# A change to a kernel

A Trainium2 kernel in raw Bass. Each change is traced through the code before it is run; then its result is given, and at the end why.

## The inputs

From the reference program:

~~~python
kernel_name = 'mk_dlrm_tower_d1_rec_r8_0ac960'
~~~

The reference program's inputs, by name, type and shape:

~~~text
dense_ctx: float32 [512, 16]
ids: int32 [512, 39]
tbl_0: float32 [125000, 16]
tbl_1: float32 [1250, 16]
tbl_2: float32 [12500, 16]
tbl_3: float32 [1000, 16]
tbl_4: float32 [1250, 16]
tbl_5: float32 [1250, 16]
tbl_6: float32 [1000, 16]
tbl_7: float32 [1000, 16]
tbl_8: float32 [12500, 16]
tbl_9: float32 [1000, 16]
tbl_10: float32 [12500, 16]
tbl_11: float32 [12500, 16]
tbl_12: float32 [125000, 16]
tbl_13: float32 [12500, 16]
tbl_14: float32 [1250, 16]
tbl_15: float32 [125000, 16]
tbl_16: float32 [12500, 16]
tbl_17: float32 [1000, 16]
tbl_18: float32 [12500, 16]
tbl_19: float32 [125000, 16]
tbl_20: float32 [1000, 16]
tbl_21: float32 [12500, 16]
tbl_22: float32 [12500, 16]
tbl_23: float32 [1250, 16]
tbl_24: float32 [125000, 16]
tbl_25: float32 [12500, 16]
tbl_26: float32 [1000, 16]
tbl_27: float32 [1000, 16]
tbl_28: float32 [12500, 16]
tbl_29: float32 [1250, 16]
tbl_30: float32 [1250, 16]
tbl_31: float32 [125000, 16]
tbl_32: float32 [1000, 16]
tbl_33: float32 [125000, 16]
tbl_34: float32 [12500, 16]
tbl_35: float32 [125000, 16]
tbl_36: float32 [1250, 16]
tbl_37: float32 [1000, 16]
tbl_38: float32 [125000, 16]
W_top1: float32 [272, 512]
b_top1: float32 [512]
W_top2: float32 [512, 256]
b_top2: float32 [256]
W_top3: float32 [256, 1]
L0_rec_w0: float32 [39, 39, 128]
L0_rec_w1: float32 [39, 64, 128]
L0_rec_w2: float32 [39, 64, 128]
L0_rec_b0: float32 [128]
L0_rec_b1: float32 [128]
L0_rec_b2: float32 [128]
~~~

## The kernel

This version passes the check below.

~~~python
import concourse.bass as bass
from concourse import mybir
from contextlib import ExitStack
BATCH, FIELDS, DIM = 512, 39, 16
PART = 128
OUT = 128
KEEP = OUT // 2
SUB = 32
N = DIM * SUB
CHUNKS = BATCH // SUB
BODY = 4
LOOPS = CHUNKS // BODY
BY = PART // SUB
GATHERS = -(-FIELDS // BY)
ROT = FIELDS // 2 + 1
ROT_PER_TILE = PART // FIELDS
T0 = -(-ROT // ROT_PER_TILE)
ROWS0 = ROT_PER_TILE * FIELDS
LAST0 = (ROT - (T0 - 1) * ROT_PER_TILE) * FIELDS
T1 = -(-FIELDS // 2)
WRAP = 2 * GATHERS
GT = 2
G0 = -(-T0 // GT)
G1 = T1 // GT
SPLIT = {0: (1,), 1: (2, 5, 8), 2: (2, 5, 8)}
WHOLE_CHUNK = G0 + 2 * G1 - sum(map(len, SPLIT.values()))
SPLIT_CHUNK = sum(map(len, SPLIT.values()))
WHOLE_SLOTS = 4
RAW_SLOTS = 2
PART_SLOTS = 4
LAG = 2
SECTION = 4
SECTIONS = T1 // SECTION
STORES = 5
H1, H2, DENSE = 512, 256, 16
def tower(nc, A, fields, out):
    fp32, fp32r, i32 = mybir.dt.float32, mybir.dt.float32r, mybir.dt.int32
    ALU, ACT = mybir.AluOpType, mybir.ActivationFunctionType
    RELU = ACT.Relu
    with ExitStack() as ctx:
        def sb(name, shape, dt=fp32):
            return ctx.enter_context(nc.sbuf_tensor(name, shape, dt))
        def bank(name):
            return ctx.enter_context(nc.psum_tensor(name, [PART, N], fp32))
        def sem(name):
            return ctx.enter_context(nc.semaphore(name))
        w0 = sb("w0", [PART, T0, OUT])
        w1 = sb("w1", [PART, T1, OUT])
        w2 = sb("w2", [PART, T1, OUT])
        w_high = sb("w_high", [PART, GT * SPLIT_CHUNK + 2, OUT], fp32r)
        w_low = sb("w_low", [PART, GT * SPLIT_CHUNK + 2, OUT], fp32r)
        wt3 = sb("wt3", [PART, H2 // PART])
        bias = sb("bias", [PART, 3])
        bt1 = sb("bt1", [PART, H1 // PART])
        bt2 = sb("bt2", [PART, H2 // PART])
        ident = sb("ident", [PART, PART])
        ids_all = sb("ids_all", [PART, CHUNKS, GATHERS], i32)
        base = sb("base", [PART, GATHERS], i32)
        rows_all = sb("rows_all", [PART, CHUNKS, GATHERS], i32)
        idx = sb("idx", [PART, GATHERS], i32)
        emb = sb("emb", [PART, GATHERS * DIM])
        xt = sb("xt", [PART, 2, PART])
        rot = sb("rot", [ROWS0, T0, N])
        rep = sb("rep", [ROWS0, N])
        bc = sb("bc", [PART, T1, N])
        whole = sb("whole", [PART, WHOLE_SLOTS, GT, N])
        raw = sb("raw", [PART, RAW_SLOTS, GT, N])
        high = sb("high", [PART, PART_SLOTS, GT, N], fp32r)
        low = sb("low", [PART, PART_SLOTS, GT, N], fp32r)
        stack_raw = sb("stack_raw", [PART, N])
        stack = sb("stack", [PART, N], fp32r)
        direct = [sb(f"direct{n}", [PART, 2, N]) for n in range(2)]
        halves = [sb(f"sum{n}", [PART, 2, n * SUB]) for n in (8, 4, 2)]
        logits = sb("logits", [PART, 2, BATCH])
        dense = sb("dense", [PART, BATCH // PART, DENSE])
        denseT = sb("denseT", [DENSE, BATCH])
        w0_rev = whole[:, 0:2].rearrange("p a b n -> p (a b n)")[:, 0:T0 * OUT].rearrange("p (t s) -> p t s", s=OUT)
        wt1 = bc[:, 0:2, :]
        wt1_dense = bc[0:DENSE, 2, :]
        wt2 = bc[:, 3:5, :].rearrange("p a (b n) -> p (a b) n", n=H2)
        h1 = whole[:, 0:2].rearrange("p a b n -> p (a b) n")
        h2 = whole[:, 2]
        y = whole[0:1, 3, 0]
        z = [bank(f"z{n}") for n in range(3)]
        xk = [bank(f"xk{n}") for n in range(2)]
        tp = bank("tp")
        top = [bank(f"top{n}") for n in range(2)]
        h1_banks = (top[0], top[1], tp, z[0])
        ids_in = sem("ids_in")
        w0_in = sem("w0_in")
        w12_in = sem("w12_in")
        small_in = sem("small_in")
        top_in = sem("top_in")
        ident_zero = sem("ident_zero")
        ident_ready = sem("ident_ready")
        w0_ready = sem("w0_ready")
        idx_ready = sem("idx_ready")
        gathered = sem("gathered")
        transposed = sem("transposed")
        xt_ready = sem("xt_ready")
        stored = sem("stored")
        rot_free = sem("rot_free")
        bc_free = sem("bc_free")
        rot_first = sem("rot_first")
        rot_rest = sem("rot_rest")
        bc_in = [sem(f"bc_in{n}") for n in range(SECTIONS)]
        whole_ready = sem("whole_ready")
        whole_free = sem("whole_free")
        raw_ready = sem("raw_ready")
        high_ready = sem("high_ready")
        low_ready = sem("low_ready")
        parts_free = sem("parts_free")
        stack_ready = sem("stack_ready")
        stack_high = sem("stack_high")
        stack_low = sem("stack_low")
        stack_free = sem("stack_free")
        w_split = sem("w_split")
        sp_step = sem("sp_step")
        z_read = [sem(f"z_read{n}") for n in range(3)]
        x_ready = [sem(f"x_ready{n}") for n in range(2)]
        direct_free = sem("direct_free")
        summed = sem("summed")
        dense_t = sem("dense_t")
        dense_ready = sem("dense_ready")
        h1_done = sem("h1_done")
        h1_ready = sem("h1_ready")
        h2_done = sem("h2_done")
        h2_ready = sem("h2_ready")
        y_done = sem("y_done")
        y_ready = sem("y_ready")
        written = sem("written")
        pool_step = sem("pool_step")
        block = ctx.enter_context(nc.Block())
        CHUNK_ROWS = (FIELDS + WRAP) * N
        STEP = [(1, g) for g in range(G1)] + [(0, g) for g in range(G0)] + [(2, g) for g in range(G1)]
        def is_split(layer, g):
            return g in SPLIT[layer]
        def number(layer, g, final):
            kind = is_split(layer, g)
            n = sum(is_split(*x) == kind for x in STEP[:STEP.index((layer, g))])
            first = sum(is_split(0, h) == kind for h in range(G0))
            return n + (0 if final and layer == 2 else first)
        def whole_at(c, layer, g, final=False):
            return c * WHOLE_CHUNK + number(layer, g, final)
        def split_at(c, layer, g, final=False):
            return c * SPLIT_CHUNK + number(layer, g, final)
        S0 = len(SPLIT[0])
        SPLIT_GROUPS = [x for x in STEP if is_split(*x)]
        PARTS_AT = {x: GT * n for n, x in enumerate(SPLIT_GROUPS)}
        FIRST_WHOLE = next(g for g in range(G0) if not is_split(0, g))
        def split_before(c):
            return c * SPLIT_CHUNK + (S0 + len(SPLIT[1]))
        ROWS = (ROWS0, PART, PART)
        HEAD = 1
        HEAD2 = 1
        split_weights = [(GT * n + u, (w0, w1, w2)[layer], GT * g + u)
                         for n, (layer, g) in enumerate(SPLIT_GROUPS) for u in range(GT)]
        split_weights += [(GT * SPLIT_CHUNK + n, w, T1 - 1) for n, w in enumerate((w1, w2))]
        @block.sync
        def _(sp):
            sp.dma_start(ids_all[:, :, :], A["ids"]).then_inc(ids_in, 16)
            sp.dma_start(base[:, :], A["base"]).then_inc(ids_in, 16)
            full = (T0 - 1) * ROWS0
            for src, dst in ((A["w0_fwd"], w0), (A["w0_rev"], w0_rev)):
                sp.dma_start(dst[0:ROWS0, 0:T0 - 1, :], src[0:full, :].rearrange("(t p) s -> p t s", p=ROWS0)).then_inc(w0_in, 16)
                sp.dma_start(dst[0:LAST0, T0 - 1, :], src[full:full + LAST0, :]).then_inc(w0_in, 16)
            for name, dst in (("L0_rec_w1", w1), ("L0_rec_w2", w2)):
                flat = A[name].rearrange("h k s -> (h k) s")
                body = (T1 - 1) * PART
                sp.dma_start(dst[:, 0:T1 - 1, :], flat[0:body, :].rearrange("(t p) s -> p t s", p=PART)).then_inc(w12_in, 16)
                for part in range(2):
                    sp.dma_start(dst[part * KEEP:(part + 1) * KEEP, T1 - 1, :], flat[body:body + KEEP, :]).then_inc(w12_in, 16)
            def load_rotations(at):
                for r in range(ROT_PER_TILE):
                    src = bass.AP(fields.tensor, at, [[N, FIELDS], [1, N]])
                    sp.dma_start(rep[r * FIELDS:(r + 1) * FIELDS, :], src).then_inc(rot_first, 16)
                for first, last, arrived in ((0, GT, rot_first), (GT, T0, rot_rest)):
                    for r in range(ROT_PER_TILE):
                        tiles = len(range(r + first * ROT_PER_TILE, min(ROT, last * ROT_PER_TILE), ROT_PER_TILE))
                        src = bass.AP(fields.tensor, at + (first * ROT_PER_TILE + r) * N, [[N, FIELDS], [ROT_PER_TILE * N, tiles], [1, N]])
                        sp.dma_start(rot[r * FIELDS:(r + 1) * FIELDS, first:first + tiles, :], src).then_inc(arrived, 16)
            def load_broadcasts(at, c):
                for n in range(SECTIONS):
                    sp.wait_ge(bc_free, c * SECTIONS + (n + 1))
                    for parity in range(2):
                        first = 2 * SECTION * n + parity
                        tiles = len(range(first, min(FIELDS, 2 * SECTION * (n + 1)), 2))
                        src = bass.AP(fields.tensor, at + first * N, [[0, KEEP], [2 * N, tiles], [1, N]])
                        sp.dma_start(bc[parity * KEEP:(parity + 1) * KEEP, SECTION * n:SECTION * n + tiles, :], src).then_inc(bc_in[n], 16)
                src = bass.AP(fields.tensor, at + (FIELDS - 1) * N, [[0, KEEP], [1, N]])
                sp.dma_start(bc[KEEP:PART, T1 - 1, :], src).then_inc(bc_in[SECTIONS - 1], 16)
            def body(i, last):
                for q in range(BODY):
                    c = i * BODY + q
                    load_broadcasts((i * BODY + q) * CHUNK_ROWS, c)
                    if q < BODY - 1 or not last:
                        sp.wait_ge(stored, (c + 2) * (16 * STORES))
                        sp.sem_inc(sp_step, 1)
                        sp.wait_ge(rot_free, c + 1)
                        sp.sem_inc(sp_step, 1)
                        load_rotations((c + 1) * CHUNK_ROWS)
            sp.wait_ge(stored, 16 * STORES)
            load_rotations(0)
            with sp.Fori(0, LOOPS - 1) as i:
                body(i, False)
            body(LOOPS - 1, True)
            sp.wait_ge(bc_free, (CHUNKS + 1) * SECTIONS)
            sp.dma_start(wt1[:, :, :], A["W_top1"][0:2 * OUT, :].rearrange("(t p) n -> p t n", p=PART)).then_inc(top_in, 16)
            sp.dma_start(wt1_dense[:, :], A["W_top1"][2 * OUT:2 * OUT + DENSE, :]).then_inc(top_in, 16)
            sp.dma_start(wt2[:, :, :], A["W_top2"].rearrange("(t p) n -> p t n", p=PART)).then_inc(top_in, 16)
            sp.wait_ge(y_ready, 1)
            sp.dma_start(out.rearrange("(a b) c -> a (b c)", a=1), y).then_inc(written, 16)
            sp.wait_ge(written, 16)
        @block.gpsimd
        def _(pool):
            pool.memset(ident[:, :], 0.0).then_inc(ident_zero, 1)
            pool.wait_ge(ident_zero, 1)
            pool.affine_select(out=ident[:, :], in_=ident[:, :], compare_op=ALU.not_equal, fill=1.0,
                               base=0, pattern=[[-1, PART]], channel_multiplier=1).then_inc(ident_ready, 1)
            pool.wait_ge(ids_in, 32)
            pool.tensor_tensor(rows_all[:, :, :], ids_all[:, :, :], base[:, None, :].to_broadcast([PART, CHUNKS, GATHERS]), ALU.add).then_inc(idx_ready, 1)
            def gather():
                for j in range(GATHERS):
                    pool.indirect_dma_start(emb[:, j * DIM:(j + 1) * DIM], None, A["tables"],
                                            bass.IndirectOffsetOnAxis(idx[:, j:j + 1], 0)).then_inc(gathered, 16)
            for c in range(2):
                pool.wait_ge(idx_ready, c + 1)
                if c:
                    pool.wait_ge(transposed, c)
                pool.tensor_copy(idx[:, :], rows_all[:, c, :]).then_inc(idx_ready, 1)
                pool.wait_ge(idx_ready, c + 2)
                gather()
            def body(i, last):
                for q in range(BODY):
                    c = i * BODY + q
                    if not (last and q >= BODY - 2):
                        pool.wait_ge(transposed, c + 2)
                        pool.sem_inc(pool_step, 1)
                        pool.tensor_copy(idx[:, :], rows_all[:, c + 2, :]).then_inc(idx_ready, 1)
                        pool.wait_ge(idx_ready, c + 4)
                        pool.sem_inc(pool_step, 1)
                        gather()
                    for layer in range(3):
                        pool.wait_ge(z_read[layer], c + 2)
                    src = direct[q % 2]
                    width = DIM
                    for n, dst in enumerate(halves + [logits[:, :, bass.ds(c * SUB, SUB)]]):
                        width //= 2
                        pool.wait_ge(summed, c * 4 + (n + 1))
                        if n == 1:
                            pool.sem_inc(direct_free, 1)
                        dst = dst[:, :, :]
                        pool.tensor_tensor(dst, src[:, :, 0:width * SUB], src[:, :, width * SUB:2 * width * SUB], ALU.add).then_inc(summed, 1)
                        src = dst
            pool.sem_inc(summed, 1)
            with pool.Fori(0, LOOPS - 1) as i:
                body(i, False)
            body(LOOPS - 1, True)
        @block.scalar
        def _(act):
            for layer in range(3):
                act.dma_start(bias[:, layer:layer + 1], A[f"L0_rec_b{layer}"].rearrange("(s a) -> s a", a=1)).then_inc(small_in, 16)
            act.dma_start(dense[:, :, :], A["dense_ctx"].rearrange("(j p) c -> p j c", p=PART)).then_inc(small_in, 16)
            with nc.allow_non_contiguous_dma(reason="small columns"):
                act.dma_start(wt3[:, :], A["W_top3"].rearrange("(t p) n -> p (t n)", p=PART)).then_inc(top_in, 16)
                act.dma_start(bt1[:, :], A["b_top1"].rearrange("(t p) -> p t", p=PART)).then_inc(top_in, 16)
                act.dma_start(bt2[:, :], A["b_top2"].rearrange("(t p) -> p t", p=PART)).then_inc(top_in, 16)
            def store(c, first=False):
                act.wait_ge(transposed, c + 1)
                if not first:
                    act.wait_ge(stored, c * (16 * STORES))
                head = PART // DIM
                rest = (GATHERS - head) * DIM
                act.activation(xt[:, 0, :], tp[:, 0:PART], ACT.Copy).then_inc(xt_ready, 1)
                act.activation(xt[0:rest, 1, :], tp[0:rest, PART:2 * PART], ACT.Copy).then_inc(xt_ready, 1)
                act.wait_ge(xt_ready, c * 2 + 2)
                at = c * CHUNK_ROWS
                turns = GATHERS * N
                for to, parts in ((0, BY), (FIELDS * N, 2)):
                    act.dma_start(bass.AP(fields.tensor, at + to, [[SUB, PART], [turns, parts], [1, SUB]]),
                                  xt[:, 0, 0:parts * SUB].rearrange("p (f b) -> p f b", b=SUB)).then_inc(stored, 16)
                    parts = min(parts, BY - 1)
                    act.dma_start(bass.AP(fields.tensor, at + (to + head * N), [[SUB, rest], [turns, parts], [1, SUB]]),
                                  xt[0:rest, 1, 0:parts * SUB].rearrange("p (f b) -> p f b", b=SUB)).then_inc(stored, 16)
                act.dma_start(bass.AP(fields.tensor, at + (FIELDS - 1) * N, [[SUB, DIM], [1, SUB]]),
                              xt[0:DIM, 1, (BY - 1) * SUB:PART]).then_inc(stored, 16)
            def kept(layer):
                act.activation(xk[layer][0:KEEP, :], z[layer][0:KEEP, :], RELU, bias=bias[0:KEEP, layer:layer + 1]).then_inc(x_ready[layer], 1)
                act.activation(xk[layer][KEEP:OUT, :], z[layer][0:KEEP, :], RELU, bias=bias[0:KEEP, layer:layer + 1]).then_inc(x_ready[layer], 1)
            def layer0_out(c, b):
                act.wait_ge(whole_free, whole_at(c, 0, G0 - 1) + (1 + WHOLE_SLOTS))
                act.wait_ge(stack_ready, c * 2 + 3)
                kept(0)
                act.wait_ge(direct_free, c + 2)
                act.activation(direct[b][0:KEEP, 0, :], z[0][KEEP:OUT, :], RELU, bias=bias[KEEP:OUT, 0:1]).then_inc(z_read[0], 1)
            def layer1_out(c, b):
                act.wait_ge(stack_free, c * 2 + 2)
                act.wait_ge(stack_ready, c * 2 + 2)
                kept(1)
                act.activation(direct[b][KEEP:OUT, 0, :], z[1][KEEP:OUT, :], RELU, bias=bias[KEEP:OUT, 1:2]).then_inc(z_read[1], 1)
            def layer2_out(c, b):
                act.wait_ge(stack_free, c * 2 + 3)
                act.activation(direct[b][:, 1, :], z[2][:, :], RELU, bias=bias[:, 2:3]).then_inc(z_read[2], 1)
            def high_part(count, k, layer):
                act.wait_ge(raw_ready, count + 1)
                act.wait_ge(parts_free, count + 1)
                m = ROWS[layer]
                act.activation(high[0:m, k % PART_SLOTS], raw[0:m, k % RAW_SLOTS], ACT.Copy).then_inc(high_ready, 1)
            def high_group(i, q, layer, g, final):
                high_part(split_at(i * BODY + q, layer, g, final), split_at(q, layer, g, final), layer)
            def stack_part(c, n):
                act.wait_ge(stack_ready, c * 2 + (n + 3))
                act.wait_ge(stack_free, c * 2 + (n + 1))
                act.activation(stack[:, :], stack_raw[:, :], ACT.Copy).then_inc(stack_high, 1)
            def body(i, last):
                for q in range(BODY):
                    c = i * BODY + q
                    final = last and q == BODY - 1
                    for g in SPLIT[1][HEAD:]:
                        high_group(i, q, 1, g, final)
                    stack_part(c, 0)
                    if not final:
                        for g in SPLIT[0]:
                            high_group(i, q, 0, g, final)
                    layer1_out(c, q % 2)
                    for g in SPLIT[2][:HEAD2]:
                        high_group(i, q, 2, g, final)
                    if not final:
                        layer0_out(c, (q + 1) % 2)
                    if not (last and q >= BODY - 2):
                        store(c + 2)
                    for g in SPLIT[2][HEAD2:]:
                        high_group(i, q, 2, g, final)
                    stack_part(c, 1)
                    if not final:
                        for g in SPLIT[1][:HEAD]:
                            high_group(i, q + 1, 1, g, final)
                    layer2_out(c, q % 2)
            act.wait_ge(small_in, 64)
            store(0, first=True)
            act.wait_ge(dense_t, 1)
            act.activation(denseT[:, :], top[0][0:DENSE, :], ACT.Copy).then_inc(dense_ready, 1)
            act.wait_ge(w12_in, 96)
            act.wait_ge(w0_ready, 2)
            for n, w, t in split_weights:
                m = ROWS0 if w is w0 else PART
                act.activation(w_high[0:m, n, :], w[0:m, t, :], ACT.Copy).then_inc(w_split, 1)
            for n in range(S0):
                high_part(n, n, 0)
            act.wait_ge(whole_free, G0 - S0 + WHOLE_SLOTS)
            kept(0)
            act.wait_ge(direct_free, 1)
            act.activation(direct[0][0:KEEP, 0, :], z[0][KEEP:OUT, :], RELU, bias=bias[KEEP:OUT, 0:1]).then_inc(z_read[0], 1)
            for g in SPLIT[1][:HEAD]:
                high_group(0, 0, 1, g, False)
            store(1)
            with act.Fori(0, LOOPS - 1) as i:
                body(i, False)
            body(LOOPS - 1, True)
            act.wait_ge(top_in, 16 * 6)
            act.wait_ge(whole_free, CHUNKS * WHOLE_CHUNK + WHOLE_SLOTS)
            for m in range(H1 // PART):
                act.wait_ge(h1_done, m + 1)
                act.activation(h1[:, m, :], h1_banks[m][:, :], RELU, bias=bt1[:, m:m + 1]).then_inc(h1_ready, 1)
            for m in range(H2 // PART):
                act.wait_ge(h2_done, m + 1)
                act.activation(h2[:, m, :], z[1 + m][:, :], RELU, bias=bt2[:, m:m + 1]).then_inc(h2_ready, 1)
            act.wait_ge(y_done, 1)
            act.activation(y, xk[0][0:1, :], ACT.Copy).then_inc(y_ready, 1)
        @block.vector
        def _(dve):
            dve.wait_ge(w0_in, 64)
            nc.vector.tensor_tensor(w0[0:ROWS0, 0:T0 - 1, :], w0[0:ROWS0, 0:T0 - 1, :], w0_rev[0:ROWS0, 0:T0 - 1, :], ALU.add).then_inc(w0_ready, 1)
            nc.vector.tensor_tensor(w0[0:LAST0, T0 - 1, :], w0[0:LAST0, T0 - 1, :], w0_rev[0:LAST0, T0 - 1, :], ALU.add).then_inc(w0_ready, 1)
            dve.sem_inc(whole_free, WHOLE_SLOTS)
            dve.sem_inc(low_ready, RAW_SLOTS)
            dve.sem_inc(parts_free, PART_SLOTS)
            dve.sem_inc(stack_ready, 2)
            dve.sem_inc(stack_low, 1)
            dve.sem_inc(stack_free, 1)
            dve.sem_inc(bc_free, SECTIONS)
            dve.sem_inc(direct_free, 2)
            dve.wait_ge(w12_in, 96)
            dve.wait_ge(w_split, len(split_weights))
            for n, w, t in split_weights:
                m = ROWS0 if w is w0 else PART
                nc.vector.tensor_tensor(w_low[0:m, n, :], w[0:m, t, :], w_high[0:m, n, :], ALU.subtract).then_inc(w_split, 1)
            dve.wait_ge(w0_ready, 2)
            def layer0_products(whole_count, whole_k, split_count, split_k, fills):
                dve.wait_ge(rot_first, fills * (32 * ROT_PER_TILE))
                w = n = 0
                for g in range(G0):
                    if g == 1:
                        dve.wait_ge(rot_rest, fills * (16 * ROT_PER_TILE))
                    tiles = slice(GT * g, GT * g + GT)
                    twice = rep[:, None, :].to_broadcast([ROWS0, GT, N])
                    if is_split(0, g):
                        dve.wait_ge(low_ready, split_count + (n + 1))
                        nc.vector.tensor_tensor(raw[0:ROWS0, (split_k + n) % RAW_SLOTS], rot[:, tiles, :], twice, ALU.mult).then_inc(raw_ready, 1)
                        n += 1
                        continue
                    dve.wait_ge(whole_free, whole_count + (w + 1))
                    slot = (whole_k + w) % WHOLE_SLOTS
                    w += 1
                    if g < G0 - 1:
                        ins = nc.vector.tensor_tensor(whole[0:ROWS0, slot], rot[:, tiles, :], twice, ALU.mult)
                    else:
                        ins = nc.vector.tensor_tensor(whole[0:LAST0, slot, 0], rot[0:LAST0, T0 - 1, :], rep[0:LAST0, :], ALU.mult)
                    ins.then_inc(whole_ready, 1)
                for n in range(S0):
                    low_part(split_count + n, split_k + n, 0)
            def low_part(count, k, layer):
                m = ROWS[layer]
                dve.wait_ge(high_ready, count + 1)
                nc.vector.tensor_tensor(low[0:m, k % PART_SLOTS], raw[0:m, k % RAW_SLOTS], high[0:m, k % PART_SLOTS], ALU.subtract).then_inc(low_ready, 1)
            def field_products(i, q, layer, final, hook):
                c = i * BODY + q
                pending = []
                x = xk[layer - 1]
                dve.wait_ge(x_ready[layer - 1], c * 2 + 2)
                for g in range(G1):
                    if layer == 1 and g % (SECTION // GT) == 0:
                        n = g // (SECTION // GT)
                        dve.wait_ge(bc_in[n], (c + 1) * (32 if n < SECTIONS - 1 else 48))
                    if is_split(layer, g):
                        k = split_at(q, layer, g, final)
                        dve.wait_ge(low_ready, split_at(c, layer, g, final) + 1)
                        nc.vector.tensor_tensor(raw[:, k % RAW_SLOTS], bc[:, GT * g:GT * g + GT, :],
                                                x[:, None, :].to_broadcast([PART, GT, N]), ALU.mult).then_inc(raw_ready, 1)
                        pending.append(g)
                    else:
                        count = whole_at(c, layer, g, final)
                        dve.wait_ge(whole_free, count + 1)
                        slot = whole_at(q, layer, g, final) % WHOLE_SLOTS
                        if g < G1 - 1:
                            ins = nc.vector.tensor_tensor(whole[:, slot], bc[:, GT * g:GT * g + GT, :],
                                                          x[:, None, :].to_broadcast([PART, GT, N]), ALU.mult)
                        else:
                            ins = nc.vector.tensor_tensor(whole[:, slot, 0], bc[:, T1 - 2, :], x[:, :], ALU.mult)
                        ins.then_inc(whole_ready, 1)
                    if g == 0:
                        hook()
                    if pending and g - pending[0] >= LAG:
                        h = pending.pop(0)
                        low_part(split_at(c, layer, h, final), split_at(q, layer, h, final), layer)
                    if layer == 2 and g and g % (SECTION // GT) == 0:
                        release(c, g - 1, final)
                dve.wait_ge(stack_low, c * 2 + layer)
                nc.vector.tensor_tensor(stack_raw[:, :], bc[:, T1 - 1, :], x[:, :], ALU.mult).then_inc(stack_ready, 1)
                for h in pending:
                    low_part(split_at(c, layer, h, final), split_at(q, layer, h, final), layer)
                dve.wait_ge(stack_high, c * 2 + layer)
                nc.vector.tensor_tensor(stack[KEEP:PART, :], stack_raw[KEEP:PART, :], stack[KEEP:PART, :], ALU.subtract).then_inc(stack_low, 1)
                if layer == 2:
                    dve.wait_ge(stack_ready, c * 2 + 4)
                    dve.sem_inc(bc_free, 1)
            def release(c, g, final):
                for h in (g - 1, g):
                    if h < g and is_split(2, h) == is_split(2, g):
                        continue
                    if is_split(2, h):
                        dve.wait_ge(raw_ready, split_at(c, 2, h, final) + 1)
                    else:
                        dve.wait_ge(whole_ready, whole_at(c, 2, h, final) + 1)
                dve.sem_inc(bc_free, 1)
            def body(i, last):
                for q in range(BODY):
                    c = i * BODY + q
                    final = last and q == BODY - 1
                    field_products(i, q, 1, final, lambda: None)
                    def rotations_read():
                        dve.wait_ge(whole_ready, whole_at(c, 0, G0 - 1) + 1)
                        if S0:
                            dve.wait_ge(raw_ready, split_before(c) + S0)
                        dve.sem_inc(rot_free, 1)
                    if not final:
                        layer0_products(whole_at(c, 0, FIRST_WHOLE), whole_at(q, 0, FIRST_WHOLE),
                                        split_before(c), split_before(q), c + 2)
                    field_products(i, q, 2, final, (lambda: None) if final else rotations_read)
            layer0_products(0, 0, 0, 0, 1)
            dve.wait_ge(whole_ready, G0 - S0)
            dve.sem_inc(rot_free, 1)
            with dve.Fori(0, LOOPS - 1) as i:
                body(i, False)
            body(LOOPS - 1, True)
        @block.tensor
        def _(pe):
            def transposes(c, first=False):
                pe.wait_ge(gathered, (c + 1) * (16 * GATHERS))
                if not first:
                    pe.wait_ge(xt_ready, c * 2)
                nc.tensor.transpose(tp[:, 0:PART], emb[:, 0:PART], ident[:, :])
                rest = GATHERS * DIM - PART
                nc.tensor.transpose(tp[0:rest, PART:2 * PART], emb[:, PART:PART + rest], ident[:, :]).then_inc(transposed, 1)
            def split_group(count, k, layer, g):
                pe.wait_ge(low_ready, count + (1 + RAW_SLOTS))
                m, k = ROWS[layer], k % PART_SLOTS
                for u in range(GT):
                    n, out_z = PARTS_AT[layer, g] + u, z[layer][:, :]
                    nc.tensor.matmul(out_z, w_high[0:m, n, :], high[0:m, k, u], start=(g == 0 and u == 0), stop=False)
                    nc.tensor.matmul(out_z, w_low[0:m, n, :], high[0:m, k, u], start=False, stop=False)
                    ins = nc.tensor.matmul(out_z, w_high[0:m, n, :], low[0:m, k, u], start=False, stop=False)
                ins.then_inc(parts_free, 1)
            def layer0(whole_count, whole_k, split_count, split_k, c):
                pe.wait_ge(z_read[0], c + 1)
                w = n = 0
                for g in range(G0):
                    if is_split(0, g):
                        split_group(split_count + n, split_k + n, 0, g)
                        n += 1
                        continue
                    slot = (whole_k + w) % WHOLE_SLOTS
                    pe.wait_ge(whole_ready, whole_count + (w + 1))
                    w += 1
                    for t in range(GT * g, min(T0, GT * g + GT)):
                        k = ROWS0 if t < T0 - 1 else LAST0
                        ins = nc.tensor.matmul(z[0][:, :], w0[0:k, t, :], whole[0:k, slot, t - GT * g], start=(t == 0), stop=(t == T0 - 1))
                    ins.then_inc(whole_free, 1)
            def fields_layer(i, q, layer, w, final):
                c = i * BODY + q
                out_z = z[layer][:, :]
                pe.wait_ge(z_read[layer], c + 1)
                for g in range(G1):
                    if is_split(layer, g):
                        split_group(split_at(c, layer, g, final), split_at(q, layer, g, final), layer, g)
                    else:
                        pe.wait_ge(whole_ready, whole_at(c, layer, g, final) + 1)
                        slot = whole_at(q, layer, g, final) % WHOLE_SLOTS
                        for t in range(GT * g, min(T1 - 1, GT * g + GT)):
                            ins = nc.tensor.matmul(out_z, w[:, t, :], whole[:, slot, t - GT * g], start=(t == 0), stop=False)
                        ins.then_inc(whole_free, 1)
                n = GT * SPLIT_CHUNK + layer - 1
                pe.wait_ge(stack_low, c * 2 + (layer + 1))
                nc.tensor.matmul(out_z, w_high[:, n, :], stack[:, :], start=False, stop=False)
                nc.tensor.matmul(out_z, w_low[:, n, :], stack[:, :], start=False, stop=True).then_inc(stack_free, 1)
            def body(i, last):
                for q in range(BODY):
                    c = i * BODY + q
                    final = last and q == BODY - 1
                    fields_layer(i, q, 1, w1, final)
                    if not final:
                        layer0(whole_at(c, 0, FIRST_WHOLE), whole_at(q, 0, FIRST_WHOLE), split_before(c), split_before(q), c + 1)
                    if not (last and q >= BODY - 2):
                        transposes(c + 2)
                    fields_layer(i, q, 2, w2, final)
            for layer in range(3):
                pe.sem_inc(z_read[layer], 1)
            pe.wait_ge(ident_ready, 1)
            pe.wait_ge(small_in, 64)
            for j in range(BATCH // PART):
                ins = nc.tensor.transpose(top[0][0:DENSE, j * PART:(j + 1) * PART], dense[:, j, :], ident[:, :])
            ins.then_inc(dense_t, 1)
            transposes(0, first=True)
            pe.wait_ge(w0_ready, 2)
            pe.wait_ge(w12_in, 96)
            pe.wait_ge(w_split, 2 * len(split_weights))
            layer0(0, 0, 0, 0, 0)
            transposes(1)
            with pe.Fori(0, LOOPS - 1) as i:
                body(i, False)
            body(LOOPS - 1, True)
            pe.wait_ge(top_in, 16 * 6)
            pe.wait_ge(dense_ready, 1)
            pe.wait_ge(xt_ready, 2 * CHUNKS)
            pe.wait_ge(z_read[0], CHUNKS + 1)
            for m in range(H1 // PART):
                nc.tensor.matmul(h1_banks[m][:, :], wt1_dense[:, m * PART:(m + 1) * PART], denseT[:, :], start=True, stop=False)
            for at, width, chunks in ((0, BATCH - SUB, CHUNKS - 1), (BATCH - SUB, SUB, CHUNKS)):
                pe.wait_ge(summed, chunks * 4 + 1)
                for m in range(H1 // PART):
                    for t in range(2):
                        ins = nc.tensor.matmul(h1_banks[m][:, at:at + width], wt1[:, t, m * PART:(m + 1) * PART], logits[:, t, at:at + width],
                                               start=False, stop=(chunks == CHUNKS and t == 1))
                    if chunks == CHUNKS:
                        ins.then_inc(h1_done, 1)
            for layer in (1, 2):
                pe.wait_ge(z_read[layer], CHUNKS + 1)
            for t in range(H1 // PART):
                pe.wait_ge(h1_ready, t + 1)
                for m in range(H2 // PART):
                    ins = nc.tensor.matmul(z[1 + m][:, :], wt2[:, t, m * PART:(m + 1) * PART], h1[:, t, :], start=(t == 0), stop=(t == H1 // PART - 1))
                    if t == H1 // PART - 1:
                        ins.then_inc(h2_done, 1)
            pe.wait_ge(stack_ready, CHUNKS * 2 + 2)
            for t in range(H2 // PART):
                pe.wait_ge(h2_ready, t + 1)
                ins = nc.tensor.matmul(xk[0][0:1, :], wt3[:, t:t + 1], h2[:, t, :], start=(t == 0), stop=(t == H2 // PART - 1))
            ins.then_inc(y_done, 1)
def kernel(**inputs):
    import numpy as _np
    import concourse.bacc as _bacc
    from concourse import mybir as _mybir
    from concourse.bass_utils import run_bass_kernel_spmd as _run
    nc = _bacc.Bacc("TRN2", target_bir_lowering=False, num_devices=1)
    given = {k: _np.ascontiguousarray(v) for k, v in inputs.items() if k not in ("L0_rec_w0", "ids") and not k.startswith("tbl_")}
    tables = [_np.asarray(inputs[f"tbl_{f}"]) for f in range(FIELDS)]
    given["tables"] = _np.concatenate(tables, axis=0)
    starts = [0]
    for t in tables:
        starts.append(starts[-1] + t.shape[0])
    ids = _np.zeros((BY * GATHERS, BATCH), _np.int32)
    ids[0:FIELDS] = _np.asarray(inputs["ids"]).T
    given["ids"] = _np.ascontiguousarray(ids.reshape(BY, GATHERS, CHUNKS, SUB).transpose(0, 3, 2, 1).reshape(PART, CHUNKS, GATHERS))
    base = _np.zeros(BY * GATHERS, _np.int32)
    base[0:FIELDS] = starts[0:FIELDS]
    given["base"] = _np.repeat(base.reshape(BY, GATHERS), SUB, axis=0)
    w0 = _np.asarray(inputs["L0_rec_w0"])
    r, i = _np.arange(ROT)[:, None], _np.arange(FIELDS)[None, :]
    j = (i + r) % FIELDS
    given["w0_fwd"] = _np.ascontiguousarray(w0[i + 0 * r, j].reshape(ROT * FIELDS, OUT))
    rev = w0[j, i + 0 * r].reshape(ROT * FIELDS, OUT).copy()
    rev[0:FIELDS] = 0
    given["w0_rev"] = rev
    arrays, aps = {}, {}
    for name, a in given.items():
        arrays["in_" + name] = a
        aps[name] = nc.dram_tensor("in_" + name, a.shape, _mybir.dt.from_np(a.dtype), kind="ExternalInput").ap()
    fields = nc.dram_tensor("fields", (CHUNKS * (FIELDS + WRAP) * N,), _mybir.dt.float32).ap()
    out = nc.dram_tensor("out_y", (BATCH, 1), _mybir.dt.float32, kind="ExternalOutput").ap()
    tower(nc, aps, fields, out)
    result = _run(nc, [arrays], core_ids=[0])
    return result.results[0]["out_y"]
~~~

## The check

Each version is built for the chip and then run in the instruction-level simulator with its race detector on. The run must end, and the outputs must be finite and agree with the reference within bounds. A version can fail by a data race, a semaphore race, a deadlock, NaN or inf, wrong values, a read of memory that it has not written, or a refusal by the build. The simulator fills memory that was never written with NaN and refuses most reads of bytes that still belong to an earlier tile. The race detector takes semaphore waits and drains, with what follows from them, as order. Queue order serves between TensorE's matmuls and transposes, except in the row-tile case below; on another engine it does not order a compute instruction's write after an earlier compute instruction's read, whatever the distance. It also counts as data races, when nothing orders them, two engines on one PSUM bank and 32-partition quadrant, reads included; two matmuls from different row tiles of one tiling mode into one bank and quadrant; and two Pool instructions in which different Q7 cores both read or both write the same 16 partitions, the cores being counted from each operand's start partition. A wait on an engine's compute instruction covers its earlier compute instructions. Most reads of SBUF or PSUM bytes last written under another tensor's name are refused, padding included.

## Change 1, to the kernel above

~~~diff
--- before.py
+++ after.py
@@ -22,7 +22,7 @@
 GT = 2
 G0 = -(-T0 // GT)
 G1 = T1 // GT
-SPLIT = {0: (1,), 1: (2, 5, 8), 2: (2, 5, 8)}
+SPLIT = {0: (1,2), 1: (2, 5, 8), 2: (2, 5, 8)}
 WHOLE_CHUNK = G0 + 2 * G1 - sum(map(len, SPLIT.values()))
 SPLIT_CHUNK = sum(map(len, SPLIT.values()))
 WHOLE_SLOTS = 4
@@ -152,6 +152,7 @@
             return c * SPLIT_CHUNK + (S0 + len(SPLIT[1]))
         ROWS = (ROWS0, PART, PART)
         HEAD = 1
+        AHEAD = 6
         HEAD2 = 1
         split_weights = [(GT * n + u, (w0, w1, w2)[layer], GT * g + u)
                          for n, (layer, g) in enumerate(SPLIT_GROUPS) for u in range(GT)]
@@ -231,8 +232,15 @@
                 pool.wait_ge(idx_ready, c + 2)
                 gather()
             def body(i, last):
+                def stack_part(c, n):
+                    pool.wait_ge(stack_high, c * 2 + (n + 1))
+                    pool.wait_ge(summed, c * 4 + 1)
+                    pool.tensor_tensor(stack[KEEP:PART, :], stack_raw[KEEP:PART, :], stack[KEEP:PART, :], ALU.subtract).then_inc(stack_low, 1)
+                    pool.wait_ge(stack_low, c * 2 + (n + 2))
+                    pool.sem_inc(pool_step, 1)
                 for q in range(BODY):
                     c = i * BODY + q
+                    stack_part(c, 0)
                     if not (last and q >= BODY - 2):
                         pool.wait_ge(transposed, c + 2)
                         pool.sem_inc(pool_step, 1)
@@ -240,6 +248,7 @@
                         pool.wait_ge(idx_ready, c + 4)
                         pool.sem_inc(pool_step, 1)
                         gather()
+                    stack_part(c, 1)
                     for layer in range(3):
                         pool.wait_ge(z_read[layer], c + 2)
                     src = direct[q % 2]
@@ -327,11 +336,11 @@
                         high_group(i, q, 2, g, final)
                     if not final:
                         layer0_out(c, (q + 1) % 2)
-                    if not (last and q >= BODY - 2):
-                        store(c + 2)
                     for g in SPLIT[2][HEAD2:]:
                         high_group(i, q, 2, g, final)
                     stack_part(c, 1)
+                    if not (last and q >= BODY - 2):
+                        store(c + 2)
                     if not final:
                         for g in SPLIT[1][:HEAD]:
                             high_group(i, q + 1, 1, g, final)
@@ -449,8 +458,6 @@
                 nc.vector.tensor_tensor(stack_raw[:, :], bc[:, T1 - 1, :], x[:, :], ALU.mult).then_inc(stack_ready, 1)
                 for h in pending:
                     low_part(split_at(c, layer, h, final), split_at(q, layer, h, final), layer)
-                dve.wait_ge(stack_high, c * 2 + layer)
-                nc.vector.tensor_tensor(stack[KEEP:PART, :], stack_raw[KEEP:PART, :], stack[KEEP:PART, :], ALU.subtract).then_inc(stack_low, 1)
                 if layer == 2:
                     dve.wait_ge(stack_ready, c * 2 + 4)
                     dve.sem_inc(bc_free, 1)
@@ -516,11 +523,13 @@
                         k = ROWS0 if t < T0 - 1 else LAST0
                         ins = nc.tensor.matmul(z[0][:, :], w0[0:k, t, :], whole[0:k, slot, t - GT * g], start=(t == 0), stop=(t == T0 - 1))
                     ins.then_inc(whole_free, 1)
-            def fields_layer(i, q, layer, w, final):
+            def fields_layer(i, q, layer, w, final, gathers=False):
                 c = i * BODY + q
                 out_z = z[layer][:, :]
                 pe.wait_ge(z_read[layer], c + 1)
                 for g in range(G1):
+                    if gathers and g == AHEAD:
+                        transposes(c + 2)
                     if is_split(layer, g):
                         split_group(split_at(c, layer, g, final), split_at(q, layer, g, final), layer, g)
                     else:
@@ -540,9 +549,7 @@
                     fields_layer(i, q, 1, w1, final)
                     if not final:
                         layer0(whole_at(c, 0, FIRST_WHOLE), whole_at(q, 0, FIRST_WHOLE), split_before(c), split_before(q), c + 1)
-                    if not (last and q >= BODY - 2):
-                        transposes(c + 2)
-                    fields_layer(i, q, 2, w2, final)
+                    fields_layer(i, q, 2, w2, final, not (last and q >= BODY - 2))
             for layer in range(3):
                 pe.sem_inc(z_read[layer], 1)
             pe.wait_ge(ident_ready, 1)
~~~

### Trace

1. The diff, in order.
 - `SPLIT[0]` goes from `(1,)` to `(1,2)`. It sizes `w_high`/`w_low` and the `whole`, `raw`, `high`, `low` counts.
 - `AHEAD = 6` is a new constant.
 - Pool gets its own `stack_part`: waits on `stack_high`, `summed`, `stack_low`; reads `stack_raw` and `stack`, writes `stack[64:128]`.
 - Pool calls it before the gather block and after it.
 - Scalar: `store(c + 2)` moves after `stack_part(c, 1)`.
 - Vector loses its `stack_high` wait and the stack subtract.
 - Tensor: `transposes(c + 2)` moves into layer 2 at g == 6, bank `tp`.

2. Constants. T0=7, G0=4, G1=10, ROWS0=117, LAST0=78. `WHOLE_CHUNK` = 4+20-8 = 16 and `SPLIT_CHUNK` = 8. Four chunks per loop trip give 64 wholes (0 mod 4) and 32 splits (0 mod 4 and mod 2), so static slots agree across trips. Wholes in total: 2 + 15·16 + 14 = 256, which equals the tail's `CHUNKS * WHOLE_CHUNK`.

3. Is group 2 of layer 0 a legal split? It holds tiles 4 and 5, both with 117 rows; tile 6 with 78 rows is group 3 and stays whole. Group 0 still carries `start=True`. `split_weights` has 18 entries, the buffers have GT·8+2 = 18, and the waits use 18 and 36. Every weight tile is written before it is read.

4. Space. `w_high` and `w_low` grow by 1024 B each. All SBUF tensors sum to about 179 KiB per partition, against about 208 KiB usable. PSUM keeps eight banks.

5. Split indices. Chunk c: layer 1 takes 8c+2..4, layer 0 takes 8c+5,6, layer 2 takes 8c+7..9. `split_before(c)` = 8c+5 matches. In the last chunk layer 2 starts at 8c+5, right after 8c+4. Scalar's highs run 3,4,5,6,7,8,9,10 above 8c, still in order.

6. Can two raw products stand before any low in `layer0_products`? Prologue: `low_ready` starts at 2, and the waits are 1 and 2. In the body they are 8c+6 and 8c+7, needing 8c+4 and 8c+5 lows done. Layer 1's pending lows were issued before, and their highs come before layer 0's on Scalar. `RAW_SLOTS` = 2 holds both products. `high` index 8c+6 needs 8c+3 freed groups, thus layer 1 group 2, which Tensor reaches without the stack. No cycle here.

7. Prologue waits. Scalar waits `whole_free` ≥ 2+4, which is met by group 3, last in Tensor order. Vector waits `whole_ready` ≥ 2 before `rot_free`; group 3's product is after both raw products in the queue, and a wait on it covers the earlier ones. In the body, `rotations_read` waits `raw_ready` ≥ 8c+7, exactly the second layer 0 split.

8. The subtract moved to Pool: who writes its inputs? `stack_high` ≥ 2c+n+1 follows Scalar's copy, which waited for `stack_ready` 2c+n+3 from Vector. So `stack_raw` and `stack` are written. Operands are all SBUF, all start at partition 64, and no PSUM is touched. The fp32/fp32r mix is that of the Vector form; the Trainium skill does not say anything against fp32r output on this engine, so a small legality risk stays.

9. What did the removed Vector wait protect? The next `stack_raw` write: Vector still runs `dve.wait_ge(stack_low, c * 2 + layer)`. For c=0 the values are 1 (initial) and 2 (Pool's first). Pool's increment follows its `stack_high` wait, so Scalar's read is covered too. Scalar's next write of `stack` waits `stack_free`, after Tensor, after Pool. Tensor's read of rows 0..63, written by Scalar, is reached through `stack_low` the same way.

10. Is `stack_low` now a semaphore race, with Vector and Pool both incrementing? Vector's initial increment comes before its first `stack_ready` product, and Pool's first increment needs that product through `stack_high`. The two are ordered, and each later value has one source.

11. Pool core conflicts. The page "GPSIMD Engine Reference" of the Trainium skill warns that consecutive Pool instructions are no barrier between cores. The new operands start at 64 while the neighbours start at 0, so cores differ. Before it: `pool.wait_ge(summed, c * 4 + 1)` covers the last `logits` add (1+4c), and `idx_ready` c+4 covers the index copy. After it: `pool.wait_ge(stack_low, c * 2 + (n + 2))`, values 2 and 3 for c=0, 32 and 33 for c=15. Chunks 14 and 15 have two stack parts in a row with that wait between.

12. Gathers beside the second stack part: are they ordered? `stack_high` 2c+2 does not imply that Tensor has passed g == 6 (the whole at group 9 only needs group 3 free), so ten gathers may still be in flight. They read `idx` and write `emb`, disjoint from `stack`. The conflict would exist only if an indirect DMA's index read counted as a per-core access; it is a DMA, so this stays a modest risk.

13. Moved transposes. At g == 6 of chunk c, Tensor waits `gathered` (c+3)·160 and `xt_ready` 2(c+2). The gather follows Pool's `stack_part(c, 0)`, which needs Scalar's first stack copy and nothing from layer 2. `transposed` c+2 came from chunk c-1 (prologue for c=0). `xt_ready` comes from `store(c+1)` in chunk c-1. `tp` is a separate bank from `z[2]`, so the open accumulation keeps its bits. Chunks 14 and 15 pass False, matching Pool and Scalar.

14. Moved store: can Scalar be held up? Highs 5 and 8 of layer 2 and `stack_part(c, 1)` precede it. Tensor reaches g == 6 with groups 2 and 5 of layer 2, whose highs were issued. Vector's stack product needs wholes past g == 6 at most through earlier ones, never the store. Then the store waits `transposed` c+3, already reachable. Next chunk's rotations need `stored` (c+3)·80, issued in this chunk. Next `layer1` high 8c+10 follows the store and does not feed it.

15. Second Pool stack part against the sums: sums(c) need `z_read[2]` c+2, which needs `stack_free` 2c+3, which needs Pool's own part, placed earlier. `layer0_out(c)` needs `direct_free` c+2 from sums(c-1), placed before `stack_part(c, 0)`. The chain ends.

16. Tail. `xt_ready` 32, `stack_ready` 34, `bc_free` 85 and `z_read` 17 all keep their totals. The bc release still follows `stack_ready` 2c+4. The three-term split on one more group stays close to fp32.

17. Weighing: no fault was found. The riskiest new access is Pool's write of `stack[64:128]`, closed by `pool.wait_ge(stack_high, ...)`, the `summed` wait in front and the `stack_low` wait behind it. What remains is the in-flight gathers of step 12 and fp32r on Pool. The forecast is that the version should pass.

Verdict before the run: it passes the check (chance of passing: 80 in 100).

### Result

The version failed with a data race.

~~~text
RaceCondition: Serialization hazard (Pool instruction with Q7 core 4 reading SBUF partitions 64-79 then Pool instruction with Q7 core 0 reading SBUF partitions 64-79): the earlier instruction completes at semaphore $109 >= 480 and engine Pool has only waited for $109 >= 320 when the current instruction issues; two Q7 cores both reading, or both writing, the same 16 SBUF partitions at the same time can corrupt data and hang the Pool engine (seen on trn2 hardware). Make the Pool engine wait for the earlier instruction's completion before it issues the current one.
Earlier instruction:
I-754 :  PL DMACopy out=[dt.float32@emb_set+144:[[160, 128], [1, 16]]] in=[dt.float32@in_tables_set:[[16, 1295000], [1, 16]], dt.int32@idx_set+9:[[10, 128], [1, 1]], R[Pool_last_index_752]] queue=qPoolDynamic mode=Copy oob_is_err=True cce_op=AluOpType.bypass single_packet=False ant_dge_precooked=False  update:S[gathered]+=16
Current instruction:
I-757 :  PL TensorTensor wait:S[summed]>=R[Pool_tmp_702] out=[dt.float32r@stack_set+32768:[[512, 64], [1, 512]]] in=[dt.float32@stack_raw_set+32768:[[512, 64], [1, 512]], dt.float32r@stack_set+32768:[[512, 64], [1, 512]]] op=AluOpType.subtract  update:S[stack_low]++1
~~~

## Trying a fix

Step 12 names this conflict: I-754, chunk 2's last gather, reads idx 64-79 through core 4; I-757 uses core 0. Its completion is $109 = 3·160 = 480, while `transposed` implies only 320. Pool must wait for `gathered` after body's gather(), before `stack_part(c, 1)`.

~~~diff
--- before.py
+++ after.py
@@ -249,4 +249,5 @@
                         pool.sem_inc(pool_step, 1)
                         gather()
+                        pool.wait_ge(gathered, (c + 3) * (16 * GATHERS))
                     stack_part(c, 1)
                     for layer in range(3):
~~~

The wait reaches 480 for c=0 and 2560 for c=13, so no gather is open at the second subtract. The first subtract is covered: `stack_high` 2c+1 follows store(c + 1), hence `transposed` c+2 and its gathers. The gathers need only earlier transposes and what stands before them in Pool's queue, `stack_part(c, 0)` included, so no cycle appears, and `gathered` gains no increment. A second fault hidden behind this one is the main risk, but the other Pool neighbours are closed by `summed`, `idx_ready` and `stack_low`. Chance of passing: 88 in 100.

The patched version passed the check.

The run confirms that one wait after body's `gather()` closes the reported conflict and hides no second fault; the patched version was not run on a chip. The patch cures the fault by real completion order. It gives up the overlap of the gathers with the second subtract. For the sums it adds no new order with the gathers, because their `z_read[2]` wait already follows `transposes(c + 2)`. No other place needs mending.

## Why change 1 failed

The deciding rule is in the check: two Pool instructions whose different Q7 cores both read, or both write, the same 16 partitions need a completion wait or an explicit drain between them.

Before the change no Pool operand started at partition 64. The sums start at 0, and their `z_read` waits follow the transposes. The two moves also took away what `stack_high` could have carried: Scalar's `store(c + 2)` stood before its `stack_part(c, 1)`, and Tensor's `transposes(c + 2)` stood before layer 2. The `SPLIT` edit plays no part.

A chip would be exposed too, since this hazard is real on trn2; the failing version was not run on one.

The trace in hindsight. Step 12 went wrong. It posed the right question and rightly found that "ten gathers may still be in flight". It then dismissed them with "it is a DMA, so this stays a modest risk". The check speaks of "two Pool instructions" and makes no exception for DMAs. "Disjoint from `stack`" is no answer either, because the rule concerns partitions, not bytes.

Step 11 looked at Pool's neighbours but covered only the compute ones: the index copy, the `logits` add and the other stack part. The nearest neighbour before `stack_part(c, 1)` is the gather, in every chunk that issues one.

Step 17 kept the gathers as a residual risk and still forecast a pass. Steps 13 and 14 examined the moves for deadlock, and the transposes for their PSUM bank, but not for the order they had given Pool. The patched version supplies that order with a wait of Pool's own.

To carry over. When two Pool instructions have operands that start at different partitions, compare the Q7 cores partition by partition, an indirect DMA's index read included. Where different cores both read, or both write, the same 16 partitions, require a wait or an explicit drain that implies the earlier instruction's completion; for these gathers completion is the last DMA's full `gathered` count. When transposes or stores move later, list which waits had carried that count.
